# A change to a kernel

A Trainium2 kernel in raw Bass. Each change is traced through the code before it is run; then its result is given, and at the end why.

## The inputs

From the reference program:

~~~python
kernel_name = 'mk_hybrid_d2_jaxref_r8_86de9d'
~~~

The reference program's inputs, by name, type and shape:

~~~text
L0_attn_a_input_tensor: float32 [1, 2048, 128]
L0_attn_a_in_proj_w: float32 [512, 128]
L0_attn_a_conv_w: float32 [256, 4]
L0_attn_a_conv_b: float32 [256]
L0_attn_a_x_proj_w: float32 [40, 256]
L0_attn_a_dt_proj_w: float32 [256, 8]
L0_attn_a_dt_proj_b: float32 [256]
L0_attn_a_A_log: float32 [256, 16]
L0_attn_a_D: float32 [256]
L0_attn_a_out_proj_w: float32 [128, 256]
L0_attn_a_norm_w: float32 [128]
L0_attn_a_ffn_w1: float32 [512, 128]
L0_attn_a_ffn_b1: float32 [512]
L0_attn_a_ffn_w2: float32 [128, 512]
L0_attn_a_ffn_b2: float32 [128]
L0_attn_a_ffn_norm_w: float32 [128]
L0_attn_b_g_ln: float32 [128]
L0_attn_b_Wq: float32 [128, 128]
L0_attn_b_Wkv: float32 [128, 256]
L0_attn_b_Wo: float32 [128, 128]
L0_ffn_Wg: float32 [8, 128]
L0_ffn_W1: float32 [8, 256, 128]
L0_ffn_b1: float32 [8, 256]
L0_ffn_W2: float32 [8, 256, 128]
L0_ffn_b2: float32 [8, 256]
L0_ffn_W3: float32 [8, 128, 256]
L0_ffn_b3: float32 [8, 128]
L1_attn_a_W_in: float32 [128, 512]
L1_attn_a_conv_w: float32 [256, 4]
L1_attn_a_conv_b: float32 [256]
L1_attn_a_W_x: float32 [256, 40]
L1_attn_a_W_dt: float32 [8, 256]
L1_attn_a_b_dt: float32 [256]
L1_attn_a_A_log: float32 [256, 16]
L1_attn_a_D: float32 [256]
L1_attn_a_W_out: float32 [256, 128]
L1_attn_b_w_in: float32 [384, 128]
L1_attn_b_w_out: float32 [128, 128]
L1_ffn_qweights: int32 [6, 128, 128]
L1_ffn_scales: float32 [6, 128, 8]
L1_ffn_biases: float32 [6, 128]
L1_ffn_lora_a: float32 [6, 32, 128]
L1_ffn_lora_b: float32 [6, 128, 32]
L1_ffn_ln_gamma: float32 [3, 128]
L1_ffn_ln_beta: float32 [3, 128]
~~~

## The kernel

This version passes the check below. Parts that the changes do not touch are left out, as marked.

~~~python
from contextlib import ExitStack, contextmanager
import concourse.bass as bass
import numpy as np
from concourse import mybir
F32 = mybir.dt.float32
BF16 = mybir.dt.bfloat16
I32 = mybir.dt.int32
ALU = mybir.AluOpType
ACT = mybir.ActivationFunctionType
AX = mybir.AxisListType
ds = bass.ds
P = 128
TOK = 2048
NT = TOK // P
CH = 512
NC = TOK // CH
TPC = CH // P
D_IN = 256
NH2 = D_IN // P
NS = 16
# ... lines 21 to 23 left out
SPL = 3
SCT = 1024
NSC = TOK // SCT
FF = 512
NF = FF // P
NE = 8
EF = 256
NEF = EF // P
HEADS = 16
DH = P // HEADS
PAIRS = SPL * SPL * DH
ALIBI = 12
NEG = -1e30
QL = 6
LORA = 32
SB = P // HEADS
class Memory:
    count = 0
    def __init__(self, nc, ctx, tag):
        self.nc, self.ctx, self.tag = nc, ctx, tag
# ... lines 44 to 46 left out
    def sb(self, n, shape, dt=F32):
        return self.ctx.enter_context(self.nc.sbuf_tensor(self.name(n), list(shape), dt))
    def ps(self, n, shape, dt=F32):
        return self.ctx.enter_context(self.nc.psum_tensor(self.name(n), list(shape), dt))
    def sem(self, n):
        return self.nc.alloc_semaphore(self.name(n))
@contextmanager
def fresh_semaphores(nc):
    before = nc.snapshot_sems()
# ... lines 56 to 60 left out
def chunk(c):
    return slice(c * CH, (c + 1) * CH)
class Weights(dict):
    pass
def group(m, dram, tag, names):
# ... lines 66 to 69 left out
    for n in names:
        src = dram[f"{tag}_{n}"]
# ... lines 72 to 75 left out
    for dst, src, sem in loads:
        eng.dma_start(dst[tuple(slice(None) for _ in dst.shape)], src).then_inc(sem, 16)
class LayerNorm:
    def __init__(self, m, g, x, xn, xT=None, turned=None, rounds=1, w=None, first=0, last=NC):
        self.g, self.x, self.xn, self.xT, self.turned, self.rounds, self.w = g, x, xn, xT, turned, rounds, w
        self.first, self.last = first, last
# ... lines 82 to 89 left out
    def at(self, c, r):
        return self.rounds * (c - self.first) + r
    def here(self, c):
        return self.first <= c < self.last
# ... lines 94 to 101 left out
    def moments(self, dve, c, r=0):
# ... lines 103 to 110 left out
        dve.tensor_scalar(self.var_eps[:, tiles], self.mean_var[:, tiles, 1], 1e-5, None, ALU.add).then_inc(self.var_ready, 1)
# ... lines 112 to 137 left out
    def copy(self, act, c):
# ... lines 139 to 141 left out
        act.activation(self.xT[:, chunk(c)], self.turned[:, c % 2, :], ACT.Identity,
                       scale=1.0 if self.w is None else self.w["gain"][:, 0:1]).then_inc(self.copied, 1)
def mamba(nc, g, w, tag, x, xn, finish, normed, loads=()):
    with ExitStack() as ctx:
        m = Memory(nc, ctx, tag)
        gate = m.sb("gate", [P, NH2, TOK])
        u = m.sb("u", [P, NH2, TOK])
        with ExitStack() as inner:
            mi = Memory(nc, inner, tag)
            delta = mi.sb("delta", [P, NH2, TOK])
            du = mi.sb("du", [P, NH2, TOK])
            bc3 = mi.sb("bc3", [SPL * 2 * NS, TOK], BF16)
            bc_dram = nc.dram_tensor(tag + "_bc_rows", (2 * NS, TOK), F32, kind="Internal").ap()
# ... lines 155 to 159 left out
def mamba_inputs(nc, g, w, tag, x, xn, u, gate, delta, du, bc3, bc_dram, neg_a, diag_d, normed, loads):
    with ExitStack() as ctx:
# ... lines 162 to 207 left out
        def _(pe):
            pe.wait_ge(w.loaded, w.full)
            for k, (what, c, h) in enumerate(items):
# ... lines 211 to 215 left out
                    if what == "u" or what == "gate":
# ... lines 217 to 219 left out
                        pe.matmul(bank(what, c, h), wt, xT[:, chunk(c)], start=True, stop=True).then_inc(made, 1)
# ... lines 221 to 231 left out
        def _(act):
# ... lines 233 to 242 left out
            for s in range(NC + 2):
                if 2 <= s < NC + 2:
                    c = s - 2
                    for h in range(NH2):
                        act.wait_ge(conv, tap(c, CONV - 2, h))
                        act.activation(u[:, h, chunk(c)], u[:, h, chunk(c)], ACT.Silu).then_inc(u_ready, 1)
# ... lines 249 to 260 left out
                if 2 <= s < NC + 2:
                    c = s - 2
                    act.wait_ge(made, product_made("xd", c))
                    act.activation(xd[:, chunk(c)], bank("xd", c)[0:XDBL, :], ACT.Copy).then_inc(xd_ready, 1)
                    act.wait_ge(xd_ready, c + 1)
                    if c >= 2:
                        act.wait_ge(stacked[c % 2], 16 * SPL * (c // 2))
                    act.activation(parts[:, 0, c % 2, :], xd[:, chunk(c)], ACT.Copy).then_inc(split_0, 1)
                if 1 <= s <= NC:
                    c = s - 1
                    for h in range(NH2):
                        act.wait_ge(made, product_made("gate", c, h))
                        act.activation(gate[:, h, chunk(c)], bank("gate", c, h), ACT.Silu).then_inc(gate_ready, 1)
# ... lines 274 to 278 left out
        def _(dve):
# ... lines 280 to 286 left out
            for s in range(NC + 1):
# ... lines 288 to 298 left out
                if 1 <= s <= NC:
# ... lines 300 to 303 left out
                    for k in range(CONV - 1):
                        for h in range(NH2):
                            if k:
                                dve.wait_ge(conv, tap(c, k - 1, h))
                            dve.scalar_tensor_tensor(u[:, h, chunk(c)], raw[:, h, k + c * CH:k + (c + 1) * CH],
                                                     w["conv_w"][:, h, k:k + 1], u[:, h, chunk(c)],
                                                     ALU.mult, ALU.add).then_inc(conv, 1)
            for c in range(NC):
                dve.wait_ge(delta_ready, NH2 * (c + 1))
                dve.tensor_tensor(du[:, :, chunk(c)], delta[:, :, chunk(c)], u[:, :, chunk(c)], ALU.mult).then_inc(du_ready, 1)
        @block.gpsimd
        def _(pool):
            norm.power(pool, 0)
            for s in range(STEPS):
# ... lines 318 to 324 left out
                if 2 <= s < NC + 2:
# ... lines 326 to 329 left out
                    pool.tensor_tensor(rest[:, c % 2, :], xd[:, chunk(c)], parts[:, 0, c % 2, :], ALU.subtract).then_inc(rest_ready, 1)
        @block.sync
        def _(sp):
            start_loads(sp, loads)
            for c in range(NC):
                sp.wait_ge(xd_ready, c + 1)
                sp.dma_start(bc_dram[:, chunk(c)], xd[RANK:XDBL, chunk(c)]).then_inc(c_stored, 16)
# ... lines 337 to 341 left out
            for s in range(2):
                sp.wait_ge(stacked[s], 16 * SPL * NC // 2)
            sp.wait_ge(g.late.loaded, g.late.full)
def mamba_scan(nc, g, tag, u, delta, du, bc3, bc_dram, neg_a, diag_d, gate):
    with ExitStack() as ctx:
# ... lines 347 to 352 left out
        part = [m.sb(f"part{s}", [P, CH]) for s in range(2)]
# ... lines 354 to 368 left out
        cleared = m.sem("cleared")
# ... lines 370 to 373 left out
        def time(q, first=0, last=SCT):
# ... lines 375 to 378 left out
        def _(pe):
            def rows(q):
# ... lines 381 to 409 left out
        def _(act):
            for q in range(STEPS):
# ... lines 412 to 419 left out
                act.activation(drive[:, 1, MADE[1]:SCT], part[q % 2][:, :], ACT.Copy).then_inc(part_placed, 1)
        @block.vector
        def _(dve):
            dve.memset(carry[:, :, :], 0.0).then_inc(cleared, 1)
            dve.wait_ge(cleared, 1)
            def step(q):
# ... lines 426 to 429 left out
                for h in range(NH2):
# ... lines 431 to 438 left out
                    dve.tensor_tensor_scan(state[half(q, h)][:, :], decay[half(q, h)][:, :], drive[:, h, :],
                                           carry[:, h, q % NS:q % NS + 1], ALU.mult, ALU.add).then_inc(scanned, 1)
# ... lines 441 to 481 left out
def mamba_out_add(nc, g, w, tag, x, xn, gated, raw, eff_all, bias3):
    with ExitStack() as ctx:
# ... lines 484 to 498 left out
        def _(sp):
            sp.wait_ge(parts_ready, SPL)
            for s in range(SPL):
                sp.dma_start(bias3[s:s + 1, :, :], parts[:, s, :]).then_inc(stacked, 16)
            sp.wait_ge(stacked, 16 * SPL)
# ... lines 504 to 517 left out
        def _(dve):
# ... lines 519 to 537 left out
            for c in range(NC):
                dve.wait_ge(summed, c + 1)
                xc = x[:, TPC * c:TPC * (c + 1), :]
                dve.tensor_tensor(xc, acc[:, c, :].rearrange("p (j f) -> p j f", f=P), xc, ALU.add).then_inc(added, 1)
# ... lines 542 to 549 left out
def mamba_out_ffn(nc, g, w_out, w, tag, x, xn, gated):
    with ExitStack() as ctx:
# ... lines 552 to 644 left out
        def _(dve):
# ... lines 646 to 651 left out
            def rms_of_r():
                link(dve.tensor_tensor(sq[:, :, :], r[:, :, :], r[:, :, :], ALU.mult))
                link(dve.tensor_reduce(ms[:, :], sq[:, :, :], AX.X, ALU.add))
                dve.tensor_scalar(ms[:, :], ms[:, :], 1.0 / P, 1e-12, ALU.mult, ALU.add).then_inc(ms_ready, 1)
                norms[0] += 1
                dve.wait_ge(rms_ready, norms[0])
            def first(c):
                dve.wait_ge(o_ready, c + 1)
                dve.tensor_tensor(r[:, :, :], pso[:, :].rearrange("p (j f) -> p j f", f=P),
                                  xn[:, TPC * c:TPC * (c + 1), :], ALU.add).then_inc(o_read, 1)
# ... lines 662 to 667 left out
            def second(c):
                dve.wait_ge(f2_ready, c + 1)
                dve.tensor_tensor(r[:, :, :], ps2[:, :].rearrange("p (j f) -> p j f", f=P),
                                  hm[:, TPC * c:TPC * (c + 1), :], ALU.add).then_inc(f2_read, 1)
# ... lines 672 to 677 left out
                dve.tensor_tensor(xc, r[:, :, :], xc, ALU.add).then_inc(added, 1)
# ... lines 679 to 689 left out
def moe(nc, g, w, tag, x, xn, next_rounds):
    with ExitStack() as ctx:
# ... lines 692 to 701 left out
        oT = m.sb("oT", [P, CH])
# ... lines 703 to 725 left out
        exp_done = m.sem("exp_done")
# ... lines 727 to 746 left out
        def _(pe):
# ... lines 748 to 750 left out
            def product(c, e):
                for f in range(NEF):
# ... lines 753 to 756 left out
                    pe.matmul(pso[:, :], w["w3_T"][:, e, f, :], hid[:, k % SL, :], start=k == 0,
                              stop=k == K - 1, skip_group_check=True).then_inc(hid_free, 1)
            def add_b3(c):
                pe.matmul(pso[:, :], w["b3"][:, :], comb_T[:, tokens(c)], start=False, stop=False,
                          skip_group_check=True)
# ... lines 762 to 818 left out
        def _(act):
# ... lines 820 to 826 left out
            def tail(c, more):
# ... lines 828 to 831 left out
                act.activation(oT[:, :], pso[:, :], ACT.Copy).then_inc(o_free, 1)
# ... lines 833 to 837 left out
            for k in range(K):
# ... lines 839 to 841 left out
                if k == 6:
                    act.wait_ge(gap_ready, 1)
                    act.activation(e_gap[:, :, :], gap[:, :, :], ACT.Exp).then_inc(exp_done, 1)
                if k in (11, 13):
                    for c in range(k - 11, k - 9):
                        act.wait_ge(comb_turned, c + 1)
                        act.activation(comb_T[:, chunk(c)], psp[:, c % 2, :], ACT.Copy).then_inc(comb_copied, 1)
# ... lines 849 to 852 left out
        def _(dve):
# ... lines 854 to 879 left out
            def softmax():
                dve.wait_ge(exp_done, 1)
# ... lines 882 to 884 left out
            def put_weights():
                link(dve.tensor_tensor(is0[:, :, :], is0[:, :, :], spread(weight0[:, :, :], NE), ALU.mult))
                link(dve.tensor_tensor(is1[:, :, :], is1[:, :, :], spread(weight1[:, :, :], NE), ALU.mult))
                dve.tensor_tensor(is0[:, :, :], is0[:, :, :], is1[:, :, :], ALU.add).then_inc(weights_ready, 1)
            def make_mid(c, k, slot):
# ... lines 890 to 892 left out
                dve.scalar_tensor_tensor(mid[:, slot, :], psv[:, f, :], w["b2"][:, e, f:f + 1], silu[:, k % SL, :],
                                         ALU.add, ALU.mult).then_inc(v_free, 1)
# ... lines 895 to 905 left out
            def tail(c, more):
# ... lines 907 to 911 left out
                dve.tensor_tensor(xc, pst[:, :], xc, ALU.add).then_inc(added, 1)
# ... lines 913 to 972 left out
        def _(sp):
            for c in range(NC):
                sp.wait_ge(comb_copied, c + 1)
                sp.dma_start(comb_dram[:, chunk(c)], comb_T[:, chunk(c)]).then_inc(comb_stored[c], 16)
            for c in range(NC):
                sp.wait_ge(comb_stored[c], 16)
                for e in range(NE):
# ... lines 980 to 982 left out
                    sp.dma_start(w_rows[:, n % WR, :], comb_dram[e:e + 1, chunk(c)].broadcast_to([P, CH])).then_inc(row_loaded[n % WR], 16)
def qlora_mlp(nc, g, w, tag, x, xn, more):
    with ExitStack() as ctx:
# ... lines 986 to 1018 left out
        def _(pe):
            def linear(n):
# ... lines 1021 to 1029 left out
                for j in range(TPC):
                    last = pe.matmul(psy[:, n % 2, tile(j)], hT[:, tile(TPC * c + j)], w["eff"][:, 2 * b, :],
                                     start=False, stop=True, skip_group_check=True)
# ... lines 1033 to 1064 left out
        def _(dve):
            def moments(n):
# ... lines 1067 to 1081 left out
                dve.tensor_scalar(var_eps[:, n % 2, :], mean_var[:, :, 1], 1e-5, None, ALU.add).then_inc(var_ready, 1)
            def residual(n):
                b, c = divmod(n, NC)
# ... lines 1085 to 1087 left out
                dve.scalar_tensor_tensor(hT[:, chunk(c)], psz[:, n % 2, :], w["bias_cols"][:, 2 * b + 1:2 * b + 2],
                                         hT[:, chunk(c)], ALU.add, ALU.add).then_inc(h_ready, 1)
# ... lines 1090 to 1101 left out
            for c in range(NC):
                dve.wait_ge(x_ready, c + 1)
                xc = x[:, TPC * c:TPC * (c + 1), :]
                dve.tensor_tensor(xc, psx[:, c % 2, :].rearrange("p (j f) -> p j f", f=P), xc, ALU.add).then_inc(added, 1)
# ... lines 1106 to 1147 left out
                if 1 <= n <= N:
                    normalise(n - 1)
def attention(nc, g, w, tag, dram, x, xn, alibi):
    with ExitStack() as ctx:
        m = Memory(nc, ctx, tag)
        NR = PAIRS + (ALIBI if alibi else 0)
        NR_MAX = NR + SPL
        SLOT = 4
        PSLOT = 8
        KB = 3
        QB = 3
        LEAD = 14
        TURN = 5
        LAST = HEADS - 1
# ... lines 1162 to 1164 left out
        q_dram = nc.dram_tensor(tag + "_q_parts", (HEADS, SPL, DH, TOK), BF16, kind="Internal").ap()
        k_dram = nc.dram_tensor(tag + "_k_parts", (HEADS, DH, SPL, TOK), BF16, kind="Internal").ap()
        o_dram = nc.dram_tensor(tag + "_outputs", (HEADS, P, TOK), F32, kind="Internal").ap()
        v = m.sb("v", [P, NT, P])
        with ExitStack() as early:
            me = Memory(nc, early, tag + "pr")
            xT = me.sb("xT", [P, TOK])
            rest = [me.sb(n + "_rest", [P, 2, CH]) for n in ("q", "k")]
            parts = [me.sb(n, [P, SPL, NC, CH], BF16) for n in ("q_parts", "k_parts")]
        oT = m.sb("oT", [P, 4, TOK])
        sums = m.sb("sums", [HEADS * SB, NC, 4, JT])
        o_sb = m.sb("o_sb", [P, NC, CH])
        with ExitStack() as late:
            ml = Memory(nc, late, tag + "ou")
            total = ml.sb("total", [P, 2, CH])
            upper = ml.sb("upper", [P, 2, CH])
            pair = ml.sb("pair", [P, 2, JT])
            inv = ml.sb("inv", [P, JT])
        q_op = [m.sb(f"q_op{s}", [NR_MAX, TOK], BF16) for s in range(SLOT)]
        k_op = [m.sb(f"k_op{s}", [NR_MAX, TOK], BF16) for s in range(SLOT)]
        vh = [m.sb(f"vh{s}", [P, NT, 32]) for s in range(SLOT)]
        probs = m.sb("probs", [P, PSLOT, CH])
        maxes = m.sb("maxes", [P, NT, NC])
        neg_max = m.sb("neg_max", [P, NT])
        max_rest = m.sb("max_rest", [P, NT])
        max_parts = m.sb("max_parts", [P, 2, 32], BF16)
        zeros = m.sb("zeros", [SPL * 2 * NS, 32], BF16)
        max_T = m.sb("max_T", [SPL * NT, P], BF16)
        with ExitStack() as early:
            acc = Memory(nc, early, tag + "pr").ps("acc", [P, SPL, CH])
        ps_k = m.ps("ps_k", [P, KB, CH])
# ... lines 1196 to 1203 left out
        norm = LayerNorm(m, g, x, xn, xT, turned, rounds=rounds, w=None if alibi else w, first=NC - 1)
# ... lines 1205 to 1213 left out
        op_loaded = [m.sem(f"op_loaded{s}") for s in range(SLOT)]
        alibi_loaded = m.sem("alibi_loaded")
        max_loaded = [m.sem(f"max_loaded{s}") for s in range(SLOT)]
        ones_loaded = m.sem("ones_loaded")
# ... lines 1218 to 1221 left out
        max_set = m.sem("max_set")
        neg_ready = m.sem("neg_ready")
        max_ready = m.sem("max_ready")
        chain = m.sem("chain")
# ... lines 1226 to 1231 stand in the diff
        last_back = [m.sem(f"last_back{c}") for c in range(NC)]
        last_sums = [m.sem(f"last_sums{c}") for c in range(NC)]
        paired = m.sem("paired")
        summed = m.sem("summed")
        inverted = m.sem("inverted")
        spread_ready = m.sem("spread_ready")
        upper_ready = m.sem("upper_ready")
        lower_ready = m.sem("lower_ready")
        total_ready = m.sem("total_ready")
# ... lines 1241 to 1245 left out
        BACKS = 1 + NC
# ... lines 1247 to 1253 left out
        NK = len(k_items)
        ends = [max(i for i, item in enumerate(k_items) if item[0] == c) for c in range(NC)]
        begins = [0] + [e + 1 for e in ends[:-1]]
        assert NK == NQ and NK % 4 == 0
        POSITIONS = NQ * HEADS + TURN + 1
# ... lines 1259 to 1261 left out
        for p in range(POSITIONS):
            if turned_at(p) is not None:
                turn_use[turned_at(p)] = len(item_use) + len(turn_use)
            if p < NQ * HEADS:
                item_use[p] = len(item_use) + len(turn_use)
        USES = len(item_use) + len(turn_use)
        def stream(turn, item, first, last):
            for p in range(first, min(last, POSITIONS)):
                if turned_at(p) is not None:
                    turn(turned_at(p))
                if p < NQ * HEADS:
                    item(p // NQ, p % NQ)
        def pieces(n):
            c, j, first, width = k_items[n]
            if c and j == TPC * c:
                return [(0, 0, CH - P), (3, CH - P, CH)]
            return [(min(j - TPC * c, 2) if c and j > TPC * c else j % 4, first, first + width)]
        through = [sum(len(pieces(a)) for a in range(4 * (n // 4 + 1))) for n in range(NK)]
        PIECES = through[NK - 1]
        def move_sums(eng, c):
            for r in range(4):
                eng.dma_start(sums[LAST * SB:(LAST + 1) * SB, c, r, :],
# ... lines 1284 to 1286 left out
        def _(pe):
            def project(c):
                pe.wait_ge(norm.copied, c + 1)
                for o, wt in enumerate((w["wq"], w["wk"])):
                    if c:
                        pe.wait_ge(left[o], c)
                    pe.matmul(acc[:, o, :], wt[:, :], xT[:, chunk(c)], start=True, stop=True).then_inc(projected, 1)
# ... lines 1294 to 1301 left out
            def part(t, r):
                return slice(t * P + 32 * r, t * P + 32 * r + 32)
            def turn(h):
# ... lines 1305 to 1307 left out
                for r in range(2):
                    last = pe.matmul(ps_q[32 * r:32 * r + 32, use % QB, 0:P], max_parts[:, r, :], g["ident_b"][:, :],
                                     start=True, stop=True, skip_group_check=True)
                last.then_inc(q_ready, 1)
            def item(h, n):
                t, kc = q_items[n]
                use = item_use[NQ * h + n]
                width = min(CH, (t + 1) * P - kc * CH)
# ... lines 1316 to 1319 left out
                if n == 0 and h:
                    pe.wait_ge(op_loaded[h % SLOT], 16 * OPS * (h // SLOT + (h % SLOT > 0)))
                bank_free(use)
                for r in range(4):
                    last = pe.matmul(ps_q[32 * r:32 * r + 32, use % QB, 0:width], q_op[h % SLOT][0:NR, part(t, r)],
                                     k_op[h % SLOT][0:NR, kc * CH:kc * CH + width], start=True, stop=True,
                                     skip_group_check=True)
                last.then_inc(q_ready, 1)
            def scores(b):
                h, n = divmod(b, NK)
                c, j, first, width = k_items[n]
                if n == 0:
# ... lines 1332 to 1345 stand in the diff
                if n == 0:
                    pe.wait_ge(v_ready, h + 1)
# ... lines 1348 to 1353 stand in the diff
                    if c == 0 and j:
                        pe.matmul(ps_o[rows, 0, 0:first], zeros[:, :], g["sel"][:, 0:j, :], start=True, stop=True,
                                  skip_group_check=True)
                    pe.matmul(ps_o[rows, c % 2, lo:hi], vh[h % SLOT][:, j, :], probs[:, a % PSLOT, lo - first:hi - first],
                              start=j < 4, stop=j >= TPC * c, skip_group_check=True).then_inc(pv_done, 1)
            def spread(c):
# ... lines 1360 to 1362 left out
                for j in range(SB):
                    last = pe.matmul(ps_s[:, j * JT:(j + 1) * JT], g["sel_head"][:, j, :], inv[:, :], start=True, stop=True)
# ... lines 1365 to 1372 left out
            pe.wait_ge(w.loaded, w.full)
            norm.turn(pe, 0)
            for c in range(NC):
                if c + 1 < NC:
                    norm.turn(pe, c + 1)
                project(c)
            pe.wait_ge(max_set, 3)
            stream(turn, item, 0, NQ + LEAD)
            pe.wait_ge(ones_loaded, 16 * SLOT)
            pe.wait_ge(v_copied, NC)
            for o in range(2):
                pe.wait_ge(left[o], NC)
            for b in range(KB):
                scores(b)
            for h in range(HEADS):
                for n in range(0, NK, 4):
                    for a in range(n, n + 4):
                        b = NK * h + a
# ... lines 1391 to 1397 stand in the diff
                    if h == LAST and n == 28:
                        output(0)
                    if h == LAST and n == 32:
                        spread(1)
                    if h == LAST and n == 36:
# ... lines 1403 to 1407 left out
        def _(act):
# ... lines 1409 to 1412 left out
            def exps(b):
                h, n = divmod(b, NK)
                width = k_items[n][3]
                act.wait_ge(k_ready, b + 1)
                if b >= PSLOT:
                    act.wait_ge(pv_done, (h - (n < PSLOT)) * PIECES + through[n - PSLOT])
                act.activation(probs[:, n % PSLOT, 0:width], ps_k[:, b % KB, 0:width], ACT.Exp).then_inc(exp_done, 1)
            def output(h, c):
                act.wait_ge(pv_done, h * PIECES + through[ends[c]])
# ... lines 1422 to 1437 left out
            for h in range(HEADS):
                for n in range(NK):
                    if NK * h + n + AHEAD < NK * HEADS:
                        exps(NK * h + n + AHEAD)
                    if n in ends:
                        output(h, ends.index(n))
            act.wait_ge(o_read, NC * HEADS)
            move_sums(act, NC - 1)
        @block.vector
        def _(dve):
# ... lines 1448 to 1458 left out
            def turn(h):
                use = turn_use[h]
                dve.wait_ge(q_ready, use + 1)
                dve.tensor_copy(max_T[:, :], ps_q[0:SPL * NT, use % QB, 0:P]).then_inc(q_read, 1)
            def item(h, n):
                t, kc = q_items[n]
                use = item_use[NQ * h + n]
                width = min(CH, (t + 1) * P - kc * CH)
                dve.wait_ge(q_ready, use + 1)
                found, bank = maxes[:, t, kc:kc + 1], ps_q[:, use % QB, 0:width]
                if kc == t // TPC:
                    dve.tensor_tensor_reduce(bank, bank, g["mask_q"][:, CH - width:CH], 1.0, -3e38, ALU.add, ALU.max,
# ... lines 1471 to 1479 left out
            def invert(c):
                dve.wait_ge(last_sums[c], 16 * 4)
                dve.tensor_tensor(pair[:, :, :], sums[:, c, 0:2, :], sums[:, c, 2:4, :], ALU.add).then_inc(paired, 1)
# ... lines 1483 to 1485 left out
                dve.tensor_tensor(inv[:, :], pair[:, 0, :], pair[:, 1, :], ALU.add).then_inc(summed, 1)
                dve.wait_ge(summed, c + 1)
                dve.reciprocal(inv[:, :], inv[:, :]).then_inc(inverted, 1)
            def add_partials(c):
                s = c % 2
                dve.wait_ge(last_back[c], 16 * 4)
                if c >= 2:
                    dve.wait_ge(y_ready, c - 1)
                dve.tensor_tensor(total[:, s, :], oT[:, 0, chunk(c)], oT[:, 1, chunk(c)], ALU.add).then_inc(lower_ready, 1)
                dve.wait_ge(lower_ready, c + 1)
                dve.wait_ge(upper_ready, c + 1)
                dve.tensor_tensor(total[:, s, :], total[:, s, :], upper[:, s, :], ALU.add).then_inc(total_ready, 1)
            def divide(c):
                dve.wait_ge(total_ready, c + 1)
                dve.wait_ge(spread_ready, c + 1)
                dve.tensor_tensor(total[:, c % 2, :], total[:, c % 2, :], ps_s[:, :], ALU.mult).then_inc(normed, 1)
            def add(c):
                dve.wait_ge(y_ready, c + 1)
                xc = x[:, TPC * c:TPC * (c + 1), :]
                dve.tensor_tensor(xc, ps_y[:, c % 2, :].rearrange("p (j f) -> p j f", f=P), xc, ALU.add).then_inc(added, 1)
# ... lines 1506 to 1521 left out
            dve.wait_ge(k_ready, NK * LAST)
            dve.wait_ge(o_back, 16 * BACKS * LAST)
            for c in range(NC):
# ... lines 1525 to 1529 left out
                add(c)
# ... lines 1531 to 1534 left out
        def _(pool):
            def place(h):
                if h >= SLOT:
                    pool.wait_ge(pv_done, (h - SLOT + 1) * PIECES)
                pool.tensor_copy(vh[h % SLOT][:, :, 0:DH], v[:, :, h * DH:(h + 1) * DH]).then_inc(v_ready, 1)
            def split_maxima(h):
                def part(s):
                    return max_parts[:, :, :].rearrange("p r n -> p (r n)")[:, s * NT:(s + 1) * NT]
                pool.wait_ge(neg_ready, h + 1)
                pool.tensor_copy(part(0), neg_max[:, :]).then_inc(chain, 1)
                pool.wait_ge(chain, 3 * h + 1)
                pool.tensor_tensor(part(1), neg_max[:, :], part(0), ALU.subtract).then_inc(chain, 1)
# ... lines 1547 to 1552 stand in the diff
                pool.wait_ge(left[0], c + 1)
                pool.tensor_copy(parts[0][:, 1, c, :], rest[0][:, c % 2, :]).then_inc(second_part[0], 1)
                pool.wait_ge(second_part[0], c + 1)
                pool.tensor_tensor(parts[0][:, 2, c, :], rest[0][:, c % 2, :], parts[0][:, 1, c, :],
                                   ALU.subtract).then_inc(third_part[0], 1)
            for s in range(SLOT):
                pool.memset(vh[s][:, :, :], 0.0).then_inc(v_set, 1)
            pool.wait_ge(v_set, SLOT)
            for s in range(SLOT):
                pool.memset(vh[s][:, :, DH:DH + 1], 1.0).then_inc(v_set, 1)
            pool.wait_ge(v_set, 2 * SLOT)
# ... lines 1564 to 1580 stand in the diff
            def store_parts(c):
                for s, ready in enumerate((first_part, second_part, third_part)):
                    sp.wait_ge(ready[0], c + 1)
                    sp.dma_start(q_dram[:, s, :, chunk(c)], parts[0][:, s, c, :]).then_inc(stored[c], 16)
                for ready in (first_part, second_part, third_part):
                    sp.wait_ge(ready[1], c + 1)
                sp.dma_start(k_dram[:, :, :, chunk(c)].rearrange("h d s t -> (h d) s t"),
                             parts[1][:, :, c, :]).then_inc(stored[c], 16)
            def load_tokens(h, tokens, sem):
# ... lines 1590 to 1592 left out
                sp.dma_start(q_op[h % SLOT][0:PAIRS, tokens], q_rows.broadcast_to([SPL * DH, SPL, n])).then_inc(sem, 16)
                sp.dma_start(k_op[h % SLOT][0:PAIRS, tokens], k_rows.broadcast_to([SPL, SPL * DH, n])).then_inc(sem, 16)
            def load_alibi(h, sem):
                if alibi:
                    sp.dma_start(q_op[h % SLOT][PAIRS:NR, :], dram["alibi_q"][h:h + 1, :, :].rearrange("o r t -> (o r) t")).then_inc(sem, 16)
                    sp.dma_start(k_op[h % SLOT][PAIRS:NR, :], dram["alibi_k"][h:h + 1, :, :].rearrange("o r t -> (o r) t")).then_inc(sem, 16)
            def load(h):
                load_tokens(h, slice(0, TOK), op_loaded[h % SLOT])
                load_alibi(h, op_loaded[h % SLOT])
            def load_maxima(h):
                sp.wait_ge(q_read, turn_use[h] + 1)
                sp.dma_start(q_op[h % SLOT][NR:NR_MAX, :].rearrange("s (t p) -> s t p", p=P),
                             max_T[:, :]).then_inc(max_loaded[h % SLOT], 16)
            def store(h, c):
                sp.wait_ge(o_read, NC * h + c + 1)
                for r in range(4):
                    rows = slice(32 * r, 32 * r + DH + 1)
                    sp.dma_start(o_dram[h, rows, chunk(c)], o_sb[rows, c, :]).then_inc(o_stored[c], 16)
            def load_output(h):
                for c in range(NC):
                    sp.wait_ge(o_stored[c], (h + 1) * STORES)
                rows = o_dram[h, :, :].rearrange("(r d) t -> d r t", r=4)
                sp.dma_start(oT[h * DH:(h + 1) * DH, :, :], rows[0:DH, :, :]).then_inc(o_back, 16)
                for c in range(NC):
                    sp.dma_start(sums[h * SB:(h + 1) * SB, c, :, :],
                                 rows[DH, :, chunk(c)].rearrange("r (j t) -> j r t", j=SB)).then_inc(o_back, 16)
            def move_last(c):
                sp.wait_ge(o_read, NC * LAST + c + 1)
                if c < NC - 1:
                    move_sums(sp, c)
                for r in range(4):
                    sp.dma_start(oT[LAST * DH:(LAST + 1) * DH, r, chunk(c)],
                                 o_sb[32 * r:32 * r + DH, c, :]).then_inc(last_back[c], 16)
            for s in range(SLOT):
                sp.dma_start(k_op[s][NR:NR_MAX, :], dram["ones_b"]).then_inc(ones_loaded, 16)
            load_alibi(0, alibi_loaded)
            def load_first(c):
                sp.wait_ge(stored[c], 64)
                load_tokens(0, chunk(c), head0_loaded[c])
            for c in range(NC):
                store_parts(c)
                if c:
                    load_first(c - 1)
            load_first(NC - 1)
            for h in range(1, SLOT):
                load(h)
            load_maxima(0)
            for h in range(HEADS):
                for c in range(NC):
                    if c == NC - 1:
                        if h + 1 < HEADS:
                            load_maxima(h + 1)
                        if 0 < h < LAST:
                            load_output(h - 1)
                        if h + SLOT < HEADS:
                            sp.wait_ge(k_ready, NK * (h + 1))
                            load(h + SLOT)
                    if h < LAST:
# ... lines 1651 to 1656 left out
MAMBA_FFN = ["w1_T", "b1", "w2_T", "b2_rows", "norm_w", "ffn_norm_w"]
QLORA = ["bias_cols", "gamma", "beta"]
QLORA_RAW = ["bias_0", "q_T", "scale_T", "lora_a", "lora_b_T"]
ATT0 = ["wq", "wk", "wv", "wo", "gain"]
# ... lines 1661 to 1667 stand in the diff
        m = Memory(nc, ctx, "all")
        x = m.sb("x", [P, NT, P])
        xn = m.sb("xn", [P, NT, P])
        x_loaded = m.sem("x_loaded")
        stored = m.sem("stored")
        g = group(m, dram, "c", CONST)
        g.late = group(m, dram, "c", CONST_LATE)
        g.update(g.late)
        g.norm = (m.sb("bn_stats", [P, NT, 6]), m.sb("mean_var", [P, NT, 2]), m.sb("var_eps", [P, NT]), m.sb("rstd", [P, NT]))
        m0 = group(m, dram, "m0", MAMBA)
        m0_ffn = group(m, dram, "m0", MAMBA_FFN)
        a0 = group(m, dram, "a0", ATT0)
        m1 = group(m, dram, "m1", MAMBA)
        ql = group(m, dram, "ql", QLORA)
        qr = group(m, dram, "qr", QLORA_RAW)
        a1 = group(m, dram, "a1", ATT1)
        me = group(m, dram, "me", MOE)
        ql["eff"] = m.sb("ql_eff", [P, QL, P])
        ql["bias3"] = m.sb("ql_bias3", [SPL, QL // 2, P], BF16)
        late = g.late.loads + m0_ffn.loads + me.loads + a0.loads + m1.loads + ql.loads + qr.loads + a1.loads
        with nc.Block() as block:
            @block.sync
            def _(sp):
                start_loads(sp, g.loads)
                for c in range(0, NC, 2):
                    sp.dma_start(x[:, TPC * c:TPC * (c + 1), :], dram["x"][:, TPC * c:TPC * (c + 1), :]).then_inc(x_loaded, 16)
# ... lines 1694 to 1697 left out
            def _(act):
                for c in range(1, NC, 2):
                    act.dma_start(x[:, TPC * c:TPC * (c + 1), :], dram["x"][:, TPC * c:TPC * (c + 1), :]).then_inc(x_loaded, 16)
        plan = [
            lambda: mamba(nc, g, m0, "m0", x, xn, lambda gated: mamba_out_ffn(nc, g, m0, m0_ffn, "m0o", x, xn, gated), 0, late),
            lambda: moe(nc, g, me, "e0", x, xn, 2),
            lambda: attention(nc, g, a0, "a0", dram, x, xn, False),
# ... lines 1705 to 1707 left out
            lambda: attention(nc, g, a1, "a1", dram, x, xn, True),
# ... lines 1709 to 1720 left out
def constants():
    bf = mybir.dt.np(BF16)
    k, q = np.arange(P)[:, None], np.arange(P)[None, :]
    sel = np.zeros((SPL, 2 * NS, NS, P), np.float32)
    for n in range(NS):
        sel[:, n, n] = 1
    sel_head = np.zeros((HEADS, SB, SB, HEADS, DH), np.float32)
    for h in range(HEADS):
        for b in range(SB):
            sel_head[h, b, b, h] = 1
    slopes = (2.0 ** (-8.0 / HEADS * (np.arange(HEADS, dtype=np.float32) + 1.0))).astype(np.float32)
    pos = np.arange(TOK)
    hi, lo = (pos // P * P).astype(np.float32), (pos % P).astype(np.float32)
    qa, ka = np.zeros((HEADS, ALIBI, TOK), np.float32), np.zeros((HEADS, ALIBI, TOK), np.float32)
    rest = slopes.copy()
    for s in range(SPL):
        part = rest.astype(bf).astype(np.float32)
        rest = rest - part
        for r, p in enumerate((hi, lo)):
            row = 4 * s + 2 * r
            qa[:, row], ka[:, row] = part[:, None], p
            qa[:, row + 1], ka[:, row + 1] = p, -part[:, None]
    return {
        "c_ident": np.eye(P, dtype=np.float32),
        "c_ident_b": np.eye(P, dtype=np.float32).astype(bf),
        "c_ones_row": np.ones((1, P), np.float32),
        "c_ones_3": np.ones((SPL, P), np.float32).astype(bf),
        "c_sel": sel.reshape(SPL * 2 * NS, NS, P).astype(bf),
# ... lines 1749 to 1755 stand in the diff
        "ones_b": np.ones((SPL, TOK), np.float32).astype(bf),
    }
def layouts(i):
    def halves(a):
        return a.reshape((a.shape[0] // P, P) + a.shape[1:]).swapaxes(0, 1)
    def rows(a):
        return np.broadcast_to(a, (P, P))
    r = {"x": i["L0_attn_a_input_tensor"][0].reshape(NT, P, P).swapaxes(0, 1)}
    a = {k[len("L0_attn_a_"):]: v for k, v in i.items() if k.startswith("L0_attn_a_")}
    r.update({
# ... lines 1766 to 1769 left out
        "m0_b2_rows": a["ffn_b2"][None], "m0_norm_w": rows(a["norm_w"]),
        "m0_ffn_norm_w": rows(a["ffn_norm_w"]),
# ... lines 1772 to 1790 left out
    r.update({
        "qr_q_T": a["qweights"].transpose(2, 0, 1),
        "qr_scale_T": np.repeat(a["scales"], P // a["scales"].shape[2], axis=2).transpose(2, 0, 1),
# ... lines 1794 to 1798 left out
def kernel(**inputs):
# ... lines 1800 to 1802 left out
    arrays, dram = {}, {}
    laid = layouts({k: np.asarray(v) for k, v in inputs.items()})
    for name, a in {**laid, **constants()}.items():
        a = np.ascontiguousarray(a)
        arrays[f"in_{name}"] = a
        dram[name] = nc.dram_tensor(f"in_{name}", a.shape, mybir.dt.from_np(a.dtype), kind="ExternalInput").ap()
    out = nc.dram_tensor("out_x", (P, NT, P), F32, kind="ExternalOutput").ap()
    build(nc, dram, out)
    r = run_bass_kernel_spmd(nc, [arrays], core_ids=[0])
    got = r.results[0]["out_x"].reshape(P, NT, P).swapaxes(0, 1).reshape(1, TOK, P)
    return np.ascontiguousarray(got)
~~~

## The check

Each version is built for the chip and then run in the instruction-level simulator with its race detector on. The run must end, and the outputs must be finite and agree with the reference within bounds. A version can fail by a data race, a semaphore race, a deadlock, NaN or inf, wrong values, a read of memory that it has not written, or a refusal by the build. The simulator fills memory that was never written with NaN and refuses most reads of bytes that still belong to an earlier tile.

## Change 1, to the kernel above

~~~diff
--- before.py
+++ after.py
@@ -1226,6 +1226,7 @@
         k_ready = m.sem("k_ready")
         exp_done = m.sem("exp_done")
         pv_done = m.sem("pv_done")
+        cleared = m.sem("cleared")
         o_read = m.sem("o_read")
         o_stored = [m.sem(f"o_stored{c}") for c in range(NC)]
         o_back = m.sem("o_back")
@@ -1332,14 +1333,10 @@
                     pe.wait_ge(max_loaded[h % SLOT], 16 * (h // SLOT + 1))
                 if b >= KB:
                     pe.wait_ge(exp_done, b - KB + 1)
-                d = j - TPC * c
                 for r in range(4):
                     last = pe.matmul(ps_k[32 * r:32 * r + 32, b % KB, 0:width], k_op[h % SLOT][:, part(j, r)],
-                                     q_op[h % SLOT][:, c * CH + first:c * CH + first + width], start=True, stop=d < 0,
+                                     q_op[h % SLOT][:, c * CH + first:c * CH + first + width], start=True, stop=True,
                                      skip_group_check=True)
-                for r in range(4 if d >= 0 else 0):
-                    last = pe.matmul(ps_k[32 * r:32 * r + 32, b % KB, 0:P], g["ident_b"][:, part(0, r)],
-                                     g["mask_k"][:, :], start=False, stop=True, skip_group_check=True)
                 last.then_inc(k_ready, 1)
             def times_v(h, n):
                 c = k_items[n][0]
@@ -1348,6 +1345,8 @@
                 if n in begins and NC * h + c >= 2:
                     pe.wait_ge(o_read, NC * h + c - 1)
                 pe.wait_ge(exp_done, NK * h + n + 4)
+                if n + 3 in ends:
+                    pe.wait_ge(cleared, TPC * (NC * h + c + 1))
                 for a, (r, lo, hi) in [(a, piece) for a in range(n, n + 4) for piece in pieces(a)]:
                     j, first = k_items[a][1:3]
                     rows = slice(32 * r, 32 * r + 32)
@@ -1391,7 +1390,10 @@
                         if b + KB < NK * HEADS:
                             scores(b + KB)
                         stream(turn, item, NQ + LEAD + b, NQ + LEAD + b + 1)
-                    times_v(h, n)
+                        if a == n and b:
+                            times_v(*divmod(b - 4, NK))
+                    if h == LAST and n == NK - 4:
+                        times_v(h, n)
                     if h == LAST and n == 24:
                         pe.wait_ge(q_read, USES)
                         spread(0)
@@ -1547,6 +1549,16 @@
                 pool.tensor_tensor(max_rest[:, :], neg_max[:, :], part(0), ALU.subtract).then_inc(chain, 1)
                 pool.wait_ge(chain, 3 * h + 3)
                 pool.tensor_tensor(part(2), max_rest[:, :], part(1), ALU.subtract).then_inc(max_ready, 1)
+            def clear_later_keys(h, c):
+                for n in range(ends[c] - TPC + 1, ends[c] + 1):
+                    pool.wait_ge(exp_done, NK * h + n + 1)
+                    pool.affine_select(out=probs[:, n % PSLOT, 0:P], in_=probs[:, n % PSLOT, 0:P], pattern=[[1, P]],
+                                       compare_op=ALU.is_ge, fill=0.0, base=0, channel_multiplier=-1).then_inc(cleared, 1)
+            def add_upper(c):
+                pool.wait_ge(last_back[c], 16 * 4)
+                if c >= 2:
+                    pool.wait_ge(total_ready, c - 1)
+                pool.tensor_tensor(upper[:, c % 2, :], oT[:, 2, chunk(c)], oT[:, 3, chunk(c)], ALU.add).then_inc(upper_ready, 1)
             for r in range(rounds):
                 norm.power(pool, NC - 1, r)
             for c in range(NC):
@@ -1564,17 +1576,22 @@
             pool.wait_ge(v_copied, NC)
             pool.wait_ge(max_set, 3)
             place(0)
+            split_maxima(0)
+            place(1)
             for h in range(HEADS):
-                split_maxima(h)
-                if h + 1 < HEADS:
-                    place(h + 1)
-            pool.wait_ge(k_ready, NK * LAST)
-            pool.wait_ge(o_back, 16 * BACKS * LAST)
-            for c in range(NC):
-                pool.wait_ge(last_back[c], 16 * 4)
+                for c in range(NC):
+                    if c == 1 and h + 2 < HEADS:
+                        place(h + 2)
+                    if c == NC - 1 and h + 1 < HEADS:
+                        split_maxima(h + 1)
+                    if c == NC - 1 and h == LAST:
+                        pool.wait_ge(o_back, 16 * BACKS * LAST)
+                        add_upper(0)
+                        add_upper(1)
+                    clear_later_keys(h, c)
+            for c in range(NC):
                 if c >= 2:
-                    pool.wait_ge(total_ready, c - 1)
-                pool.tensor_tensor(upper[:, c % 2, :], oT[:, 2, chunk(c)], oT[:, 3, chunk(c)], ALU.add).then_inc(upper_ready, 1)
+                    add_upper(c)
                 ahead.power(pool, c)
         @block.sync
         def _(sp):
@@ -1661,7 +1678,7 @@
 ATT1 = ["wq", "wk", "wv", "wo"]
 MOE = ["b1", "w1_T", "b2", "w2_T", "g_T", "w3_T", "b3"]
 CONST = ["ident", "minus_half"]
-CONST_LATE = ["ident_b", "ones_row", "ones_3", "sel", "iota", "mask_q", "mask_k", "sel_head"]
+CONST_LATE = ["ident_b", "ones_row", "ones_3", "sel", "iota", "mask_q", "sel_head"]
 def build(nc, dram, out):
     Memory.count = 0
     with ExitStack() as ctx:
@@ -1749,7 +1766,6 @@
         "c_iota": np.tile(np.arange(NE, 0, -1, dtype=np.float32), (P, 1)),
         "c_minus_half": np.full((P, NT), -0.5, np.float32),
         "c_mask_q": np.where(np.arange(CH)[None, :] - (CH - P) > k, NEG, 0.0).astype(np.float32),
-        "c_mask_k": np.where(k > q, NEG, 0.0).astype(bf),
         "c_sel_head": sel_head.reshape(P, SB, P),
         "alibi_q": qa.astype(bf),
         "alibi_k": ka.astype(bf),
~~~

### Trace

1. Hunks in order.
 - A new semaphore `cleared` in `attention`.
 - `scores`: the matmuls that added `mask_k` into `ps_k` go, and the `r` loop now has `stop=True`.
 - `times_v`: a new wait on `cleared` for the last group of each chunk.
 - PE main loop: `times_v` moves one group later, after the first `scores` of the next group; the last group is called at `n == NK - 4`.
 - Pool: new `clear_later_keys` (in-place `affine_select` on `probs[:, slot, 0:P]`) and `add_upper`.
 - Pool main loop: `place`, `split_maxima`, the clears and `add_upper` are interleaved; `wait_ge(k_ready, NK * LAST)` goes.
 - `mask_k` leaves `CONST_LATE` and `constants()`.

2. Counts. Chunk c has 4(c+1) key tiles, so NK = 40, `ends` = 3, 11, 23, 39 and `begins` = 0, 4, 12, 24. The list `k_items` is built on lines left out; `pieces` and `stop=j >= TPC * c` fit ascending j. The diagonal items of chunk c are then `ends[c]-3 .. ends[c]`, exactly one group of four. Pool clears n = 0..3, 8..11, 20..23 and 36..39, four increments per chunk. The PE waits for `TPC * (NC*h + c + 1)`: 4, 8, 12, 16 in head 0, and 256 at head 15, c = 3. The counts agree.

3. Does the select keep the right half? The removed mask put NEG where key k > query q. The new expression is `-p + i >= 0`, with p the key partition and i the query column, so q >= k is kept and the rest becomes 0.0. The narrowest diagonal item has first 384 and width 128, so `0:P` is written by its exp. `probs` is in SBUF and F32, legal for GpSimd.

4. Is `probs` raced? Slot n % 8 is consistent across heads because 40 is divisible by 8. ACT writes and increments `exp_done`; Pool waits for `NK*h+n+1`, selects, and increments `cleared`; PE waits for that and reads, incrementing `pv_done`. ACT's rewrite at b+8 waits for the `pv_done` of that group, so it is behind both. Consecutive Pool selects touch different slots, and each is in place on the same partitions, so the Trainium skill's warning about Q7 cores reading each other's partitions does not apply.

5. Does the later `times_v` deadlock? At b = 4 the PE issues `scores(7)`, waiting for `exp_done >= 5`, then `times_v(0,0)`. Exp item 4 uses a slot with no earlier user. In the middle, `scores(n+7)` needs exp item n+4, which needs the PV of group n-4, issued earlier. `scores(n+11)` needs exp item n+8, hence group n, issued before `scores(n+8)`. ACT blocks in `output(h, c)` at n = ends[c] after exp item ends[c]+AHEAD; PE now needs item ends[c]+1 first, so AHEAD >= 1 suffices. Its value is left out, but the name and its use as a lead make 0 implausible. At b = 40h the call is `times_v(h-1, 36)`; exp item 40h needs through[32] of head h-1, issued at a = 36. The final group is called once at h = 15, n = 36.

6. Does Pool order close a cycle? `split_maxima(h+1)` follows `clear_later_keys(h, 2)`, which needs exp item 40h+23. The last q item of head h+1 is position 40(h+2)-1, issued at b = 40h+25. If `turned_at` places the turn five positions past a head's end, PE reaches it at b = 40h+31. Before that PE waits only for clears through c = 2. `place(h+2)` waits for `(h-1)*PIECES`, satisfied by the `times_v` at b = 40(h-1). Both are reached in time, and v_ready is incremented in head order.

7. Is the dropped `k_ready` wait needed? The `late` stack closes before `q_op` is allocated. `total` is 4096 bytes, the same as `q_op0`, and `upper` lies over `q_op1`. Thus an early `upper` write could hit operands of head 13. Pool reaches `add_upper(0)` only after `clear_later_keys(15, 2)`, which waited for `exp_done >= 624`; ACT incremented that after `k_ready >= 624`. All scores of heads 0..14 precede it, and the streamed q items of head 13 are earlier still on PE. Ordered.

8. Tail. Pool waits for `o_back` and `last_back[0..1]` before clearing items 36..39. The dve section's `invert(0)` sits behind the same `o_back` value, and PE's `spread(0)` at n == 24 reads its `inv`, so `o_back` must complete without group 36. `last_back[1]` needs `output(15, 1)`, group 8. `add_upper(2)` comes after the last clears, which need exp item 39 and so PV group 28; those are issued. Its slot reuse keeps `total_ready >= c-1`. No cycle appears in the printed lines.

9. PSUM and constants. Each `ps_k` quadrant gets one start/stop matmul, and `last` is still bound. `g["ident_b"]` still serves `turn`; no printed reader of `mask_k` remains.

10. What does exp now see on the masked half? Formerly a NEG was added before `exps`, giving 0. Now ACT computes `Exp` on the raw difference for future keys. The row maximum comes from the q path, which still adds `mask_q`, so it bounds only keys k <= q. Can the exponent exceed about 88.72, the fp32 limit for exp?

11. Without ALiBi the difference is content only and probably moderate. With ALiBi, `qa`/`ka` give part*p_k - part*p_q, i.e. slope*(k - q). Head 0 has slope 2^(-0.5) = 0.7071. For q = 0 and k = 127 of a diagonal tile that is 89.80, plus content(q,k), minus the row maximum. For token 0 the maximum is content(0,0). Whenever content(q,k) exceeds the maximum by no less than -1.08, the argument passes 88.72 and exp is inf; at distance 126 (89.10) the allowance is -0.37. There are 3 such pairs per tile, 48 over 16 tiles. With small or ordinary content scores at least one qualifies almost certainly, in the `attention(... a1 ..., True)` phase.

12. Does that inf survive? `affine_select` selects instead of multiplying, so the slot becomes 0.0 before PE reads it, and the PV sums would be finite. The inf is nevertheless an actual result of an ACT instruction in `probs`. The old kernel kept every intermediate finite with NEG = -1e30. Whether a transient inf ends the run depends on how strictly the simulator tests each written value; the outcome list names inf on the way as a failure.

13. Weighing. Synchronization, aliasing and mask direction close: the riskiest ordered access is Pool's `upper` over `q_op1`, closed by `wait_ge(exp_done, NK * h + n + 1)` at head 15. The standing fault is numerical: unmasked exp for ALiBi head 0 overflows fp32 on every schedule. The forecast is an inf on the way in the second attention; if transient infinities are tolerated, the select removes them and the version would pass.

Verdict before the run: it produces NaN or inf (chance of passing: 46 in 100).

### Result

The version produced NaN or inf.

~~~text
NonfiniteError: dt.float32@a1_ps_k_587_set:[[1536, 128], [1, 512]]_acted has 14 nonfinite elements, 0.0213623046875%
~~~

## Trying a fix

Step 11 found it, with steps 10 and 12: a1_ps_k is exp's input in the ALiBi attention, [1, 512] is a 512-wide item, and the 14 nonfinite elements fit head 0's far future keys. Shifting every row's maximum bounds Exp and cancels in the division, without mask matmuls.

~~~diff
--- before.py
+++ after.py
@@ -1222,4 +1222,5 @@
         max_set = m.sem("max_set")
         neg_ready = m.sem("neg_ready")
+        shifted = m.sem("shifted")
         max_ready = m.sem("max_ready")
         chain = m.sem("chain")
@@ -1544,4 +1545,6 @@
                     return max_parts[:, :, :].rearrange("p r n -> p (r n)")[:, s * NT:(s + 1) * NT]
                 pool.wait_ge(neg_ready, h + 1)
+                pool.tensor_scalar(neg_max[:, :], neg_max[:, :], -32.0, None, ALU.add).then_inc(shifted, 1)
+                pool.wait_ge(shifted, h + 1)
                 pool.tensor_copy(part(0), neg_max[:, :]).then_inc(chain, 1)
                 pool.wait_ge(chain, 3 * h + 1)
~~~

The largest positional argument falls from 89.80 to 57.80, leaving about 31 for content. Numerators and sums both carry e^-32, well inside fp32. The separate semaphore leaves every `chain` count alone. The risk is the new write to `neg_max`: the left-out dve code likely waits for Pool's reads before rewriting it, which covers the write too. A later hidden race is possible, but passing is likelier. Chance of passing: 82 in 100.

The patched version passed the check.

The run confirms that the shift ends the overflow on these inputs and raises no race; the patched version was not run on a chip. "bounds Exp" is too strong: at head 0's farthest masked pair, content above the row's maximum by more than about 30.9 still overflows. It cures the fault within that margin, adding one Pool step per head. Given up: keys about 55 below the maximum, formerly 87, reach fp32's small end, also in the attention without ALiBi.

## Why change 1 failed

A row maximum bounds only the scores that entered it, and `mask_q` kept later keys out. Before the change, the `mask_k` matmul added NEG ahead of Exp, so those keys gave 0 whatever the bias. By the code, `affine_select` with `fill=0.0` replaces the values before PE reads them, so likely only the checker objects; no chip run exists. That a nonfinite intermediate counts comes from the message.

The trace in hindsight. Steps 10 and 11 decided it. Step 12 named the objection to a transient inf but left it open; the message settles that the simulator stops there. Step 12 misquoted the check, whose list says "NaN or inf", not inf on the way. Step 11's three pairs per tile cover distances 126 and 127; distances 124 to 127 hold 10, so the count reported shows that content scores widened the set. Its "almost certainly" was a guess about the inputs. Step 5 rested on the unprinted AHEAD, step 6 on the unprinted `turned_at`, and step 8 partly on left-out tail lines. The patched version keeps the ordering of the change and adds `shifted` inside `split_maxima`.

To carry over. When a mask before an exp is replaced by clearing after it, bound the largest exponent at the masked positions, positional bias included, against the fp32 limit near 88.72. The row maximum does not bound positions that it excluded.
